# A change to a kernel

A Trainium2 kernel in raw Bass. Each change is traced through the code before it is run; then its result is given, and at the end why.

## The inputs

The reference program's inputs, by name, type and shape:

~~~text
x: float32 [16, 256, 512]
ctx_1024: float32 [16, 256, 256]
fside_BxSx2_0: float32 [16, 256, 2]
g_xattn: float32 [1]
g_ffn: float32 [1]
L0_xattn_Wq: float32 [512, 512]
L0_xattn_Wkv: float32 [256, 1024]
L0_xattn_Wout: float32 [512, 512]
L0_xattn_bout: float32 [512]
L0_ffn_gate_w: float32 [512, 8]
L0_ffn_up_w: float32 [512, 2048]
L0_ffn_down_w: float32 [2048, 512]
L0_ffn_expert_weight: float32 [512, 512]
L0_ffn_ln_gamma: float32 [512]
L0_ffn_ln_beta: float32 [512]
~~~

## The kernel

This version passes the check below. Parts that the changes do not touch are left out, as marked.

~~~python
from contextlib import ExitStack
import numpy as np
import concourse.bass as bass
from concourse import mybir
from concourse.alu_op_type import AluOpType as ALU
F32 = mybir.dt.float32
F32R = mybir.dt.float32r
ACT = mybir.ActivationFunctionType
AX = mybir.AxisListType
P = 128
B, S, D = 16, 256, 512
CD = 256
NH, HD = 32, 16
# ... lines 14 to 18 left out
ANG = POS * HALF
TT = S // P
KC = D // P
CC = CD // P
NT = B * TT
STEPS = NH // 2
GROUPS = NH // 4
SCALE = 1.0 / float(np.sqrt(HD))
# ... lines 27 to 30 left out
INC = 16
Q_PARTS = (0, 1, 0)
K_PARTS = (0, 0, 1)
ROWS_A = 3 * HD
ROWS_B = ROWS_A + 2
STACK_DMAS = len(Q_PARTS) * 2
HALF_ROWS = P // 2
PAIR = P // (4 * HD)
PASSES = ((0, 0), (1, 0), (0, 1))
DELAY = 3
SCHEDULE = {
    0: ("X0", "a10"),
    1: ("K0",),
    2: ("Q0<", "a01"),
    3: ("m1", "Q0"),
# ... lines 46 to 50 left out
    9: ("kT1", "O0"),
    10: ("qT0",),
    11: ("aT1", "V1"),
    12: ("m0", "qT1"),
    13: ("O1",),
    14: ("V0",),
    15: ("a00",),
}
BANK = {
    "X0": "P", "Q0": "P", "X1": "P", "Q1": "P", "qT0": "P", "qT1": "P", "V0": "P",
    "K0": "M", "m1": "M", "kT0": "M", "K1": "M", "kT1": "M", "V1": "M", "m0": "M", "a00": "M",
    "a10": "T", "a01": "T", "a11": "T", "aT0": "T", "O0": "T", "aT1": "T", "O1": "T",
}
LAG = {
    "X0": 2, "Q0": 2, "X1": 2, "Q1": 2, "qT0": 2, "qT1": 2, "K0": 2, "kT0": 2, "K1": 2, "kT1": 2,
    "m0": 1, "V1": 1, "V0": 1, "m1": 0, "a00": 0,
    "a10": -1, "a01": -1, "a11": -1, "aT0": -1, "O0": -1, "aT1": -1, "O1": -1,
# ... lines 68 to 77 stand in the diff
TWO_STEP = ("X0", "X1", "qT0", "qT1", "kT0", "kT1", "aT0", "aT1", "m0", "m1")
ROPES = ("K0", "Q0", "K1", "Q1")
A_JOBS = ("a00", "a10", "a01", "a11")
X_AT = (6, 8, 10, 12)
LOOP_FROM = 2
def live(name, i):
    return not isinstance(i, int) or (2 if LAG[name] == 2 else 0) <= i + LAG[name] < B
def names_at(i, s):
    return FIRST.get(s, ()) if isinstance(i, int) and i == -1 else SCHEDULE[s]
def opened(name, b):
    return isinstance(b, int) and (name, b) in OPENING
def first_maxima(b, u):
    return isinstance(b, int) and b == 0 and u < STEPS - DELAY
def before(names, i):
    if isinstance(i, int):
        return sum(live(x, j) for j in range(-2, i) for x in names)
    return before(names, LOOP_FROM) + len(names) * (i - LOOP_FROM)
def number(name, b, two_step=False):
    i = b - LAG[name]
    names = [x for x in ORDER[BANK[name]] if not two_step or x in TWO_STEP]
    return before(names, i) + sum(live(x, i) for x in names[:names.index(name) + 1])
def total(bank):
    return sum(B - (2 if LAG[x] == 2 else 0) for x in ORDER[bank])
def last_logits(b, s):
    return isinstance(b, int) and b == B - 1 and s >= DELAY
def some(count):
    return not isinstance(count, int) or count > 0
def within(b):
    return not isinstance(b, int) or 0 <= b < B
def flamingo_gated(nc, x, ctxT, posT, g_x, g_f, wq, wkv, wout, bout, gate, up, down, wexp, gamma, beta, out):
# ... lines 108 to 110 left out
    x1_d = nc.dram_tensor("x1_scratch", [NT, P, D], F32, kind="Internal").ap()
    with ExitStack() as stack:
        def sem(name):
            return stack.enter_context(nc.semaphore(name))
# ... lines 115 to 121 left out
        pT = bank("pT", [P, 512])
        acc = [pA[:, 0, :], pA[:, 1, :], pB[:, 0, :], pB[:, 1, :]]
        opening_banks = [pP[:, :], pM[:, :], pT[:, :], pA[:, 0, :], pA[:, 1, :], pB[:, 0, :], pB[:, 1, :]]
        pU = [pO[:, :], pP[:, :]]
        pE = pT[:, :]
# ... lines 127 to 130 left out
        ident = keep("ident", [P, P])
# ... lines 132 to 140 left out
        def sb1(name, shape, dt=F32):
            return first.enter_context(nc.sbuf_tensor(name, shape, dt))
        wq_s = [sb1(f"wq{i}", [P, KC, D], F32R) for i in range(2)]
        wk_s = [sb1(f"wk{i}", [P, CC, D], F32R) for i in range(2)]
        wv_s = [sb1(f"wv{i}", [P, CC, D], F32R) for i in range(2)]
        st_q, st_k = [None, None], [None, None]
        st_q[0] = sb1("stq0", [P, STEPS, S], F32R)
        st_k[0] = sb1("stk0", [P, STEPS, S], F32R)
        qT = [sb1(f"qT{i}", [P, KC, S], F32R) for i in range(2)]
        kT = [sb1(f"kT{i}", [P, KC, S], F32R) for i in range(2)]
        ctx_raw = sb1("ctx_raw", [P, CC, S])
        ctx_s = [[sb1(f"ctx{i}{j}", [P, CC, S], F32R) for j in range(2)] for i in range(2)]
        xin = [sb1(f"xin{i}", [P, D]) for i in range(2)]
        xn = sb1("xn", [P, D])
# ... lines 155 to 161 stand in the diff
        st_k[1] = sb1("stk1", [P, STEPS, S], F32R)
        probs = sb1("probs", [P, 4, 2, TT, S])
        v_s = [sb1(f"v{i}", [P, TT, NH, HD + 1]) for i in range(2)]
        wo_s = [sb1(f"wo{i}", [P, KC, D], F32R) for i in range(2)]
        av_s = sb1("av_s", [P, GROUPS, S])
        attn = [sb1(f"attn{t}", [P, D]) for t in range(TT)]
        rden = [sb1(f"rden{i}", [P, NH // 2]) for i in range(2)]
        aT = [sb1(f"aT{i}", [P, KC, P], F32R) for i in range(2)]
        xres = [sb1(f"xres{i}", [P, D]) for i in range(2)]
        gbout = sb1("gbout", [P, D])
# ... lines 172 to 177 stand in the diff
        raw1 += [attn[0][:], attn[1][:], xres[0][:], xres[1][:]]
# ... lines 179 to 184 stand in the diff
        sin_a = av_s[:, 3, 0:NT * ANG].rearrange("p (n k) -> p n k", k=ANG)
        cos_a = av_s[:, 4, 0:NT * ANG].rearrange("p (n k) -> p n k", k=ANG)
        first.close()
        second = ExitStack()
        def sb2(name, shape, dt=F32):
            return second.enter_context(nc.sbuf_tensor(name, shape, dt))
        up_s = [sb2(f"up{i}", [P, KC, INTER], F32R) for i in range(2)]
        fT = [None, None]
        fT[0] = [sb2(f"fT0{j}", [P, KC, BLK], F32R) for j in range(2)]
        gt_s = sb2("gt", [P, KC, 2 * NEXP], F32R)
        gt_raw = sb2("gt_raw", [P, KC, NEXP])
        fx = sb2("fx", [P, D])
        gl = fx[0:2 * NEXP, :]
        fres = [sb2(f"fres{k}", [P, D]) for k in range(2)]
        y_s = sb2("y_s", [P, UT, D])
        g_gamma = sb2("g_gamma", [P, D])
        g_beta = sb2("g_beta", [P, D])
# ... lines 202 to 204 left out
        dn_s = [sb2(f"dn{i}", [P, MC, D], F32R) for i in range(2)]
        ex_s = [sb2(f"ex{i}", [P, KC, D], F32R) for i in range(2)]
        fT[1] = [sb2(f"fT1{j}", [P, KC, BLK], F32R) for j in range(2)]
        glT = sb2("glT", [P, UT, NEXP])
# ... lines 209 to 211 left out
        W1 = 2 * KC + 2 * CC
# ... lines 213 to 238 left out
        mv_made = sem("mv_made")
        ve_made = sem("ve_made")
        rstd_made = sem("rstd_made")
        xn_made = sem("xn_made")
        p_done = sem("p_done")
        p_taken = sem("p_taken")
# ... lines 245 to 250 stand in the diff
        m_taken = sem("m_taken")
        m_hi = sem("m_hi")
        m_in = sem("m_in")
        b_done = sem("b_done")
        exp_done = sem("exp_done")
        av_done = sem("av_done")
# ... lines 257 to 262 left out
        res_made = sem("res_made")
# ... lines 264 to 274 left out
        x_done = sem("x_done")
        x_taken = sem("x_taken")
# ... lines 277 to 295 left out
        for c in range(CC):
            chunks.append((wkv[c * P:(c + 1) * P, 0:D], wk_s, c))
        for c in range(KC):
            chunks.append((wq[c * P:(c + 1) * P, :], wq_s, c))
        for c in range(CC):
            chunks.append((wkv[c * P:(c + 1) * P, D:2 * D], wv_s, c))
        for c in range(KC):
            chunks.append((wout[c * P:(c + 1) * P, :], wo_s, c))
# ... lines 304 to 309 stand in the diff
            return done[BANK[name]], number(name, b)
        def taken_of(name, b):
            if opened(name, b):
                return o_taken, OPENING.index((name, b)) + 1
            return taken[BANK[name]], number(name, b)
        up_d = up.rearrange("(c p) n -> p c n", p=P)
        ffn_chunks = [("up", m) for m in range(4)]
        for m in range(MC):
            ffn_chunks.append(("dn", m))
            if m + 4 < MC:
                ffn_chunks.append(("up", m + 4))
            if m >= 8 and m < 8 + KC:
                ffn_chunks.append(("ex", m - 8))
# ... lines 323 to 327 left out
        def planned(plan, i, s):
            return plan.get((i, s)) if isinstance(i, int) else None
# ... lines 330 to 338 left out
        def raw2(k, key):
            r = y_s[:, k % 4, :]
            return r.rearrange("p (c n) -> p c n", c=KC) if key[0] == "up" else r
# ... lines 342 to 352 left out
        def _(sp):
            def load_x(b, t):
                n = b * TT + t
                if some(n - 1):
# ... lines 357 to 359 left out
            def load_ctx(b):
                if some(b):
                    sp.wait_ge(ctx_split, 2 * b)
                alone(sp)
                sp.dma_start(ctx_raw[:], ctx_d[b]).then_inc(ctx_in, INC)
            def load_stack(b, par, half, x):
                if some((b - 2) * STEPS + 8 * (half + 1)):
# ... lines 367 to 373 stand in the diff
                    for q in range(2):
# ... lines 375 to 381 stand in the diff
                    for q in range(2):
                        row = 64 * q + ROWS_A + part
                        sp.dma_start(st_q[par][row:row + 1, 8 * half:8 * half + 8, :].bitcast(F32),
                                     mT[part][q:NH // 2:2, :].bitcast(F32)).then_inc(m_in, INC)
            def load_residual(bt):
                for t in range(TT):
                    n = bt * TT + t
                    if some(bt):
                        sp.wait_ge(x1_out[t], INC * bt)
                    if isinstance(bt, int) and bt == 0:
                        sp.wait_ge(w_lo, W1 - CC - 2)
# ... lines 393 to 398 left out
            def iteration(i, par):
                if isinstance(i, int) and i < 0:
                    return
                b2, b1, bt = i + 2, i + 1, i - 1
                ending = isinstance(i, int) and i == B - 1
                if within(b1) and not opened("kT1", b1):
                    load_stack(b1, (par + 1) % 2, 1, "k")
                    load_stack(b1, (par + 1) % 2, 1, "q")
# ... lines 407 to 419 left out
                if within(b2):
                    load_stack(b2, par % 2, 0, "k")
                if within(b1):
                    load_max(b1, (par + 1) % 2, 0)
                if within(b2):
                    load_stack(b2, par % 2, 0, "q")
# ... lines 426 to 432 left out
                if k >= W1 + 4:
                    sp.wait_ge(f_lo, k - W1 - 3)
                sp.dma_start(raw2(k, key), ffn_chunk(key)[0]).then_inc(f_raw[k % 4], INC)
            def first_loads():
                sp.wait_ge(b_done, STEPS * (B - 1))
                sp.wait_ge(roped, len(ROPES) * B)
# ... lines 439 to 445 stand in the diff
                sp.dma_start(g_gamma[:], gamma.partition_broadcast(P)).then_inc(f_small, INC)
                sp.dma_start(g_beta[:], beta.partition_broadcast(P)).then_inc(f_small, INC)
                sp.dma_start(gt_raw[:], gate.rearrange("(c p) e -> p c e", p=P)).then_inc(f_small, INC)
                for u in range(UT):
                    sp.dma_start(first_fx[u][:], x1_d[u]).then_inc(first_in[u], INC)
                for key in ffn_chunks[:4]:
# ... lines 452 to 454 left out
            load_raw(0, CC)
            load_ctx(0)
            load_x(0, 1)
            load_raw(CC, EARLY)
            sp.wait_ge(ones_made, 1)
            for i in range(2):
                for q in range(2):
                    row = 64 * q + ROWS_A
                    sp.dma_start(st_k[i][row:row + 2, :, :].bitcast(F32),
                                 ones[row:row + 2, :].unsqueeze(1).to_broadcast([2, STEPS, S])).then_inc(k_ones, INC)
            load_x(1, 0)
            load_ctx(1)
            sp.dma_start(g_att[:], g_x.partition_broadcast(P)).then_inc(small_in, INC)
            sp.dma_start(g_ffn[:], g_f.partition_broadcast(P)).then_inc(small_in, INC)
            sp.dma_start(gbout[:], bout.partition_broadcast(P)).then_inc(small_in, INC)
# ... lines 470 to 485 stand in the diff
                load_w(key)
            def next_fx(j, u):
                sp.wait_ge(x_done, (UT + 2) * (j + 1) + u if u else (UT + 2) * (j + 1))
                alone(sp)
                sp.dma_start(fx[:], x1_d[(j + 1) * UT + u]).then_inc(fx_in, INC)
            def fblock(j, first_block=False, last=False):
# ... lines 492 to 504 left out
                if first_block:
                    for m in range(MC):
                        if m + 2 in X_AT:
                            next_fx(j, X_AT.index(m + 2))
# ... lines 509 to 526 left out
        def _(pool):
            nc.gpsimd.memset(ident[:], 0.0).then_inc(ident_made, 1)
# ... lines 529 to 534 left out
            nc.gpsimd.affine_select(out=ident[:], in_=ident[:], compare_op=ALU.not_equal, fill=1.0, base=0,
                                    pattern=[[-1, P]], channel_multiplier=1).then_inc(ident_made, 1)
            def inv_std(count):
                pool.wait_ge(mv_made, count)
                if some(count - 1):
                    pool.wait_ge(rstd_made, count - 1)
                alone(pool)
                nc.gpsimd.tensor_scalar_add(var_eps[:], meanvar[:, 1:2], EPS).then_inc(ve_made, 1)
                pool.wait_ge(ve_made, count)
                nc.gpsimd.tensor_tensor(rstd[:], var_eps[:], neg_half[:], ALU.pow).then_inc(rstd_made, 1)
# ... lines 545 to 551 stand in the diff
                if some(b - 1):
                    pool.wait_ge(done[BANK["V0"]], number("V0", b - 2))
                alone(pool)
                nc.gpsimd.tensor_copy(hi[:], ctx_raw[:]).then_inc(ctx_split, 1)
                pool.wait_ge(ctx_split, 2 * b + 1)
                nc.gpsimd.tensor_tensor(lo[:], ctx_raw[:], hi[:].bitcast(F32), ALU.subtract).then_inc(ctx_split, 1)
            def iteration(i, par):
                b2, bt = i + 2, i - 1
                prepares = within(b2) and not opened("K0", b2)
                if prepares:
                    inv_std(b2 * TT + 2)
                    rope_sum(b2, "K0")
                if within(bt):
                    if isinstance(i, int) and bt == 0:
                        pool.wait_ge(bias_made, 1)
                    for t in range(TT):
                        pool.wait_ge(res_in[t], INC * (bt + 1))
                        nc.gpsimd.tensor_tensor(xres[t][:], xres[t][:], gbout[:], ALU.add).then_inc(res_made, 1)
                if prepares:
                    for name in ROPES[1:]:
# ... lines 572 to 575 left out
                if isinstance(i, int) and i == B - 1:
                    for u in range(UT):
                        inv_std(NT + u + 1)
            def split_weights(low, high):
                for k in range(low, high):
                    pool.wait_ge(w_hi, k + 1)
                    _, dst, c = chunks[k]
                    nc.gpsimd.tensor_tensor(dst[1][:, c, :], raw1[k], dst[0][:, c, :].bitcast(F32),
# ... lines 584 to 591 stand in the diff
            inv_std(3)
            rope_sum(0, "K1")
            rope_sum(0, "Q1")
            inv_std(4)
            rope_sum(1, "K0")
            split_weights(EARLY, EARLY + CC)
            for name in ROPES[1:]:
                rope_sum(1, name)
            split_weights(EARLY + CC, W1)
            phase1(pool, iteration, ahead=1)
            iteration(B, B)
            def ffn_inv_std(count):
                inv_std(NT + count)
            def for_output(j, u, count):
                r = fres[u % 2]
                pool.wait_ge(fres_in[u % 2], INC * (2 * j + u // 2 + 1))
                nc.gpsimd.tensor_tensor(r[:], r[:], g_beta[:], ALU.add).then_inc(fres_made, 1)
                ffn_inv_std(count)
# ... lines 610 to 626 left out
        def _(act):
            def round_weights(low, high):
                for k in range(low, high):
                    act.wait_ge(w_raw[k], INC)
                    nc.scalar.copy(chunks[k][1][0][:, chunks[k][2], :], raw1[k]).then_inc(w_hi, 1)
# ... lines 632 to 635 left out
            def job(name, i, par):
# ... lines 637 to 639 left out
                psum = {"P": pP, "M": pM, "T": pT}[bank]
                evacuate(name, b, par, psum[:, :], taken[bank] if name[0] == "V" else hi_made[bank])
            def evacuate(name, b, par, psum, made):
                t = int(name[-1])
                act.wait_ge(*done_of(name, b))
                turned_psum = psum.rearrange("p (c s) -> p c s", c=KC)
                cut = slice(t * P, (t + 1) * P)
                if name[0] == "V":
                    if some(b - 1):
                        act.wait_ge(av_done, GROUPS * (b - 1))
                    nc.scalar.copy(v_s[par][:, t, :, 0:HD],
                                   psum.rearrange("p (h e) -> p h e", h=NH)).then_inc(made, 1)
                elif name[0] == "m":
                    if some(2 * b + t):
                        act.wait_ge(m_in, 4 * INC * (2 * b + t))
                    nc.scalar.copy(mT[0][:], psum[0:NH // 2, 0:S]).then_inc(made, 1)
                elif name[0] == "X":
                    nc.scalar.copy(xnT[0][:], turned_psum).then_inc(made, 1)
# ... lines 658 to 671 stand in the diff
                    freed = "a10" if g < GROUPS // 2 else "a11"
                    act.wait_ge(done[BANK[freed]], number(freed, b - 1))
                nc.scalar.copy(av_s[:, g, :], pO[:, 0:S]).then_inc(av_taken, 1)
            def split(key):
                k = chunk_no[key]
                act.wait_ge(f_raw[k % 4], INC * ((k - W1) // 4 + 1))
                nc.scalar.copy(ffn_chunk(key)[1][0], raw2(k, key)).then_inc(w_hi, 1)
            def turned(j, par, u):
                act.wait_ge(x_done, (UT + 2) * j + u + 1)
                src = pX0 if isinstance(j, int) and j == 0 else pX
                nc.scalar.copy(fT[par][0][:, :, u * P:(u + 1) * P],
                               src.rearrange("p (c s) -> p c s", c=KC)).then_inc(x_hi, 1)
            def iteration(i, par):
                for s in range(STEPS):
                    for name in names_at(i, s - 1) if s else names_at(i - 1, STEPS - 1):
                        if name[-1] != "<":
                            job(name, i if s else i - 1, par if s else par + 1)
# ... lines 689 to 694 stand in the diff
                        psum = pA if last_logits(i, s) and s % 2 else pB
                        nc.scalar.activation(probs[:, s % 4, :, :, :].rearrange("p a b s -> p a (b s)"),
                                             psum[:, :, :], ACT.Exp).then_inc(exp_done, 1)
                    if s % 2 == 0 and s and within(i):
                        take_av(i, s // 2 - 1)
                    elif s == 0 and within(i - 1):
# ... lines 701 to 705 left out
                if isinstance(i, int) and i == B - 1:
                    take_av(B - 1, GROUPS - 1)
                    act.wait_ge(f_small, 3 * INC)
                    nc.scalar.copy(gt_s[:, :, 0:NEXP], gt_raw[:]).then_inc(gt_hi, 1)
                    for key in ffn_chunks[4:ahead_w]:
                        split(key)
            act.wait_ge(consts_made, 1)
            nc.scalar.activation(warm[:], neg_half[:], ACT.Sin)
            round_weights(0, CC)
            for n, (name, b) in enumerate(OPENING):
# ... lines 716 to 729 stand in the diff
            phase1(act, iteration)
            def fblock(j, par, first_block=False, last=False):
                for m in range(MC):
                    a = MC * j + m
                    act.wait_ge(u_done, a + 1)
                    if some(a - 1):
# ... lines 736 to 740 left out
                    elif some(UT * j):
                        act.wait_ge(tile_done, UT * j)
                    nc.scalar.activation(hid[m % 2][0][:], relu[m % 2][:], ACT.Square).then_inc(hid_hi, 1)
                    if m == 1:
                        act.wait_ge(x_done, (UT + 2) * j + UT + 1)
                        nc.scalar.copy(gl, pX[0:2 * NEXP, :]).then_inc(x_taken, 1)
                    if not last and m in X_AT:
                        turned(j + 1, (par + 1) % 2, X_AT.index(m))
# ... lines 749 to 758 left out
            def expert_out(j, par, u):
                act.wait_ge(e_done, UT * j + u + 1)
                act.wait_ge(route_made, j + 1)
                if isinstance(j, int) and j == 0:
# ... lines 763 to 765 left out
                nc.scalar.activation(y_s[:, u, :], pE, ACT.Copy,
                                     scale=route[par % 2][:, u:u + 1]).then_inc(e_taken, 1)
# ... lines 768 to 773 left out
        def _(pe):
# ... lines 775 to 777 left out
            def product(dst, lhs, rhs, chunks_, half=None):
                low = chunks_ // 2 if half == 1 else 0
                high = chunks_ // 2 if half == 0 else chunks_
                for c in range(low, high):
                    for a, w in PASSES:
                        last = nc.tensor.matmul(dst, lhs(a, c), rhs(w, c), start=(c == 0 and (a, w) == PASSES[0]),
                                                stop=(c == chunks_ - 1 and (a, w) == PASSES[-1]))
                return last
            def turn(dst, src):
                for c in range(KC):
                    last = nc.tensor.transpose(dst[:, c * P:(c + 1) * P], src(c), ident[:])
                return last
            def job(name, i, par):
                name, half = (name[:-1], 0) if name[-1] == "<" else (name, 1 if name in CUT else None)
# ... lines 792 to 794 left out
                psum = {"P": pP, "M": pM, "T": pT}[bank]
                if half != 1:
                    if isinstance(b, int) and b == 0 and name in split_before:
                        pe.wait_ge(w_lo, split_before[name])
                    if some(number(name, b) - 1):
                        pe.wait_ge(taken[bank], number(name, b) - 1)
# ... lines 801 to 809 stand in the diff
                        pe.wait_ge(wk_lo, CC + 2)
                        pe.wait_ge(w_lo, split_before["Q0"])
                    if n >= banks:
                        pe.wait_ge(o_taken, n - banks + 1)
                    if name[0] == "Q":
                        pe.wait_ge(*taken_of("X" + name[-1], b))
                    compute(name, b, b, opening_banks[n % banks]).then_inc(o_done, 1)
                pe.wait_ge(o_taken, len(OPENING))
            def compute(name, b, par, psum, half=None):
# ... lines 819 to 822 left out
                elif name[0] == "Q":
                    last = product(psum, lambda a, c: xnT[a][:, c, :], lambda w, c: wq_s[w][:, c, :], KC, half)
                elif name[0] == "K":
                    pe.wait_ge(ctx_split, 2 * b + 2)
                    last = product(psum, lambda a, c: ctx_s[par][a][:, c, t * P:(t + 1) * P],
                                   lambda w, c: wk_s[w][:, c, :], CC, half)
                elif name[0] == "V":
                    last = product(psum, lambda a, c: ctx_s[par][a][:, c, t * P:(t + 1) * P],
                                   lambda w, c: wv_s[w][:, c, :], CC, half)
                elif name[0] == "O":
                    last = product(psum, lambda a, c: aT[a][:, c, :], lambda w, c: wo_s[w][:, c, :], KC, half)
                elif name[0] in "qk":
                    rope = name[0].upper() + name[-1]
                    pe.wait_ge(roped, len(ROPES) * b + ROPES.index(rope) + 1)
                    last = turn(psum, lambda c: rot_of(rope, b)[:, c * P:(c + 1) * P])
                elif name[0] == "m":
                    pe.wait_ge(max_done, STEPS * b + 8 * (t + 1))
                    for u in range(TT):
                        last = nc.tensor.transpose(psum[0:NH // 2, u * P:(u + 1) * P],
                                                   mneg[par][:, u, t * 16:(t + 1) * 16], ident[:])
                elif name[:2] == "aT":
                    last = turn(psum, lambda c: attn[t][:, c * P:(c + 1) * P])
                else:
                    u = int(name[1])
                    pe.wait_ge(av_taken, GROUPS * b + GROUPS // 2 * (t + 1))
                    last = turn(psum, lambda c: av_s[:, GROUPS // 2 * t + c, u * P:(u + 1) * P])
                return last
# ... lines 850 to 856 stand in the diff
                    pe.wait_ge(max_done, STEPS * b + s - (1 if two else 0))
                psum = pB if two and s % 2 else pA
                for t in range(TT):
                    for q in range(2):
                        rows = slice(64 * q, 64 * q + ROWS_A)
                        last = nc.tensor.matmul(psum[:, q, t * S:(t + 1) * S], st_q[par][rows, s, t * P:(t + 1) * P],
                                                st_k[par][rows, s, :], start=True, stop=True)
                last.then_inc(a_done, 1)
            def logits_b(b, par, s):
# ... lines 866 to 868 left out
                if two and s == DELAY:
                    pe.wait_ge(max_done, STEPS * B)
                elif some(STEPS * b + s):
                    pe.wait_ge(exp_done, STEPS * b + s - (1 if two else 0))
                psum = pA if two and s % 2 else pB
                for t in range(TT):
                    for q in range(2):
                        rows = slice(64 * q, 64 * q + ROWS_B)
                        last = nc.tensor.matmul(psum[:, q, t * S:(t + 1) * S], st_k[par][rows, s, t * P:(t + 1) * P],
                                                st_q[par][rows, s, :], start=True, stop=True)
                last.then_inc(b_done, 1)
            def times_v(b, par, g):
                pe.wait_ge(exp_done, STEPS * b + 2 * g + 2)
                if g == 0:
                    pe.wait_ge(taken[BANK["V0"]], number("V0", b))
                if some(GROUPS * b + g):
                    pe.wait_ge(av_taken, GROUPS * b + g)
                for t in range(TT):
                    for j in range(4):
                        last = nc.tensor.matmul(pO[32 * j:32 * j + HD + 1, 0:S], v_s[par][:, t, 4 * g + j, :],
                                                probs[:, (2 * g + j // 2) % 4, j % 2, t, :],
                                                start=(t == 0), stop=(t == TT - 1))
                last.then_inc(av_done, 1)
            def turned(j, u):
                n = UT * j + u
                pe.wait_ge(fxn_made, n + 1)
                start = isinstance(j, int) and j == 0
                if start and u == 0:
                    pe.wait_ge(p_taken, total("P"))
                if some((UT + 2) * j + u):
# ... lines 899 to 901 left out
            def iteration(i, par):
                for s in range(STEPS):
                    if s >= DELAY and within(i + 1):
                        logits_a(i + 1, (par + 1) % 2, s - DELAY)
                    elif s < DELAY and within(i):
                        logits_a(i, par % 2, STEPS - DELAY + s)
                    if within(i):
                        logits_b(i, par % 2, s)
                    if s % 2 == 0 and s and within(i):
                        times_v(i, par % 2, s // 2 - 1)
                    elif s == 0 and within(i - 1):
# ... lines 913 to 918 stand in the diff
            phase1(pe, iteration)
            def routing(j, par):
                pe.wait_ge(x_taken, (UT + 2) * j + UT)
                for c in range(KC):
                    for w in range(2):
                        last = nc.tensor.matmul(pX[0:2 * NEXP, :], gt_s[:, c, :], fT[par][w][:, c, :],
                                                start=(c == 0 and w == 0), stop=(c == KC - 1 and w == 1))
                last.then_inc(x_done, 1)
            def routing_turned(j):
                pe.wait_ge(x_taken, (UT + 2) * j + UT + 1)
                alone(pe)
                for u in range(UT):
                    last = nc.tensor.transpose(pX[:, 2 * u * NEXP:2 * (u + 1) * NEXP], gl[:, u * P:(u + 1) * P],
                                               ident[0:2 * NEXP, 0:2 * NEXP])
                last.then_inc(x_done, 1)
            def hidden(j, par, m, first_block):
                a = MC * j + m
                if some(a - 1):
# ... lines 937 to 941 left out
                product(pU[m % 2], lambda x_, c: up_s[x_][:, c, m * P:(m + 1) * P],
                        lambda w, c: fT[par][w][:, c, :], KC).then_inc(u_done, 1)
            def shared(j, chunks_, first_block, tiles=range(UT)):
                pe.wait_ge(hid_lo, MC * j + chunks_[-1] + 1)
                if chunks_[0] == 0 and some(UT * j):
# ... lines 947 to 958 left out
            def expert(j, par, u, first_block):
                if first_block:
                    pe.wait_ge(f_lo, chunk_no["ex", KC - 1] - W1 + 1)
                if first_block and u == 0:
                    pe.wait_ge(t_taken, total("T"))
                if some(UT * j + u):
                    pe.wait_ge(e_taken, UT * j + u)
                product(pE, lambda a, c: fT[par][a][:, c, u * P:(u + 1) * P], lambda w, c: ex_s[w][:, c, :],
                        KC).then_inc(e_done, 1)
            def fblock(j, par, first_block=False, last=False):
                for m in range(MC):
# ... lines 970 to 992 left out
                    if not last and m in X_AT:
                        turned(j + 1, X_AT.index(m))
# ... lines 995 to 1004 left out
        def _(dve):
            nc.vector.memset(pO[:, :], 0.0).then_inc(o_zeroed, 1)
            def split_weights(low, high):
                for k in range(low, high):
                    dve.wait_ge(w_hi, k + 1)
                    _, dst, c = chunks[k]
                    nc.vector.tensor_tensor(dst[1][:, c, :], raw1[k], dst[0][:, c, :].bitcast(F32),
                                            ALU.subtract).then_inc(wk_lo, 1)
# ... lines 1013 to 1018 left out
            def turns_and_rest():
# ... lines 1020 to 1023 left out
                nc.vector.tensor_scalar(turns, ang, 1.0 / two_pi, round_to, ALU.mult, ALU.add).then_inc(setup, 1)
                dve.wait_ge(setup, 2)
                nc.vector.tensor_scalar(turns, turns, -round_to, None, ALU.add).then_inc(setup, 1)
                for k, part in enumerate((hi_pi, two_pi - hi_pi)):
                    dve.wait_ge(setup, 3 + k)
                    nc.vector.scalar_tensor_tensor(ang, turns, -part, ang, ALU.mult, ALU.add).then_inc(setup, 1)
# ... lines 1030 to 1035 left out
                nc.vector.tensor_scalar(turns, turns, float(np.pi) / 2, None, ALU.add).then_inc(setup, 1)
            def mean_var(src, count):
                if some(count - 1):
                    dve.wait_ge(mv_made, count - 1)
                nc.vector.bn_stats(stats[:], src).then_inc(st_made, 1)
                dve.wait_ge(st_made, count)
                if some(count - 1):
                    dve.wait_ge(rstd_made, count - 1)
                alone(dve)
                nc.vector.bn_aggr(meanvar[:], stats[:]).then_inc(mv_made, 1)
            def normalise(dst, src, count):
                dve.wait_ge(rstd_made, count)
                return nc.vector.tensor_scalar(dst, src, meanvar[:, 0:1], rstd[:, 0:1], ALU.subtract, ALU.mult)
            def job(name, i):
# ... lines 1050 to 1052 left out
                psum = {"P": pP, "M": pM, "T": pT}[bank]
# ... lines 1054 to 1058 left out
            def evacuate(name, b, psum, freed):
                turned_psum = psum.rearrange("p (c s) -> p c s", c=KC)
                t = int(name[-1])
                cut = slice(t * P, (t + 1) * P)
                n = TT * b + t
                if name[0] == "X":
# ... lines 1065 to 1073 stand in the diff
                    xv = psum.rearrange("p (h w e) -> p h w e", w=2, e=ANG * PAIR)
                    def table(a):
                        return a[:, bass.ds(n, 1), :, :, :].rearrange("p n w k l -> p n w (k l)").to_broadcast(xv.shape)
# ... lines 1077 to 1085 stand in the diff
                                            ALU.subtract).then_inc(freed, 1)
                elif name[:2] == "aT":
                    nc.vector.tensor_tensor(aT[1][:], turned_psum, aT[0][:].bitcast(F32),
                                            ALU.subtract).then_inc(freed, 1)
                elif name[0] == "O":
                    dve.wait_ge(res_made, n + 1)
                    nc.vector.scalar_tensor_tensor(xres[t][:], psum, g_att[:, 0:1], xres[t][:],
                                                   ALU.mult, ALU.add).then_inc(freed, 1)
                else:
                    u = int(name[1])
                    heads = psum.rearrange("p (h e) -> p h e", e=32)
                    c = len(A_JOBS) * b + A_JOBS.index(name)
                    r = rden[A_JOBS.index(name) % 2]
                    nc.vector.reciprocal(r[:], heads[:, :, HD]).then_inc(rd_made, 1)
                    dve.wait_ge(rd_made, c + 1)
                    nc.vector.tensor_tensor(
                        attn[u][:, t * D // 2:(t + 1) * D // 2].rearrange("p (h e) -> p h e", e=HD),
                        heads[:, :, 0:HD], r[:].unsqueeze(2).to_broadcast([P, NH // 2, HD]),
                        ALU.mult).then_inc(freed, 1)
            def split(key):
                k = chunk_no[key]
                dve.wait_ge(w_hi, k + 1)
                hi, lo = ffn_chunk(key)[1]
                nc.vector.tensor_tensor(lo, raw2(k, key), hi.bitcast(F32), ALU.subtract).then_inc(f_lo, 1)
            def norm_in(n, count):
                tile = first_fx[n] if isinstance(n, int) and n < UT else fx
                if tile is fx and not (isinstance(n, int) and n == 0):
# ... lines 1113 to 1115 left out
                mean_var(tile[:], NT + count)
                normalise(tile[:], tile[:], NT + count).then_inc(fxn_made, 1)
            def turned(j, par, u):
                dve.wait_ge(x_hi, UT * j + u + 1)
                cut = slice(u * P, (u + 1) * P)
                src = pX0 if isinstance(j, int) and j == 0 else pX
                nc.vector.tensor_tensor(fT[par][1][:, :, cut], src.rearrange("p (c s) -> p c s", c=KC),
                                        fT[par][0][:, :, cut].bitcast(F32), ALU.subtract).then_inc(x_taken, 1)
# ... lines 1124 to 1134 left out
            def ln_apply(b, t):
                if some(TT * b + t):
                    freed, of = ("X0", b) if t else ("X1", b - 1)
# ... lines 1138 to 1146 left out
            def iteration(i, par):
                for s in range(STEPS):
                    if s >= DELAY and within(i + 1):
                        maxima(i + 1, (par + 1) % 2, s - DELAY)
                    elif s < DELAY and within(i):
                        maxima(i, par % 2, STEPS - DELAY + s)
# ... lines 1153 to 1155 left out
                    first = isinstance(i, int) and i == -1
# ... lines 1157 to 1178 left out
            split_weights(0, CC)
            two_step = 0
            for n, (name, b) in enumerate(OPENING):
# ... lines 1182 to 1186 left out
                evacuate(name, b, opening_banks[n % len(opening_banks)], o_taken)
                if (name, b) == ("X0", 0):
                    split_weights(CC, CC + 2)
                    ln_statistics(0, 1)
                    dve.wait_ge(tables, 2)
                elif (name, b) == ("K0", 0):
# ... lines 1193 to 1197 left out
                elif (name, b) == ("X0", 1):
                    ln_statistics(1, 1)
                elif (name, b) == ("qT0", 0):
# ... lines 1201 to 1206 left out
            def sum_y(j, tiles=range(UT)):
                for u in tiles:
                    dve.wait_ge(tile_done, UT * j + u + 1)
                    dve.wait_ge(e_taken, UT * j + u + 1)
                    nc.vector.tensor_tensor(y_s[:, u, :], acc[u], y_s[:, u, :], ALU.add).then_inc(y_made, 1)
            def norm_y(j, u, count):
# ... lines 1213 to 1215 left out
                mean_var(y, NT + count)
                dve.wait_ge(mv_made, NT + count)
# ... lines 1218 to 1220 left out
                dve.wait_ge(rstd_made, NT + count)
                dve.wait_ge(fres_made, n + 1)
                nc.vector.scalar_tensor_tensor(y, y, rstd[:, 0:1], fres[u % 2][:], ALU.mult,
                                               ALU.add).then_inc(out_made, 1)
            def fblock(j, par, first_block=False, last=False):
# ... lines 1226 to 1228 left out
                for m in range(MC):
# ... lines 1230 to 1240 left out
                    if m == 3:
                        dve.wait_ge(x_done, (UT + 2) * j + UT + 2)
                        halves = pX[:, 0:2 * UT * NEXP].rearrange("p (u w e) -> p u e w", u=UT, w=2)
                        nc.vector.tensor_reduce(glT[:], halves, AX.X, ALU.add).then_inc(x_taken, 1)
# ... lines 1245 to 1250 left out
                        nc.vector.tensor_tensor(route[par % 2][:], top[:, :, 0], top[:, :, 1],
                                                ALU.add).then_inc(route_made, 1)
                    if not first_block and m < UT:
                        norm_y(j - 1, m, done + m + 1)
                    if not last and m + 1 in X_AT:
                        u = X_AT.index(m + 1)
                        norm_in(UT * (j + 1) + u, done + UT + u + 1)
                    if not last and m in X_AT:
                        turned(j + 1, (par + 1) % 2, X_AT.index(m))
# ... lines 1260 to 1282 left out
def kernel(**inputs):
# ... lines 1284 to 1286 left out
    def by_slot(w):
        w = w.reshape(w.shape[0], 2, PAIR, KC, 2, HD // 2, 2)
        return w.transpose(0, 3, 1, 4, 6, 5, 2).reshape(w.shape[0], D)
    wkv = a["L0_xattn_Wkv"]
    pos = a["fside_BxSx2_0"].reshape(NT, P, POS)
    arrays = {
# ... lines 1293 to 1298 left out
        "wkv": np.concatenate([by_slot(wkv[:, :D]), wkv[:, D:]], axis=1),
# ... lines 1300 to 1312 left out
    out = nc.dram_tensor("out", (B, S, D), F32, kind="ExternalOutput").ap()
# ... lines 1314 to 1316 left out
~~~

## The check

Each version is built for the chip and then run in the instruction-level simulator with its race detector on. The run must end, and the outputs must be finite and agree with the reference within bounds. A version can fail by a data race, a semaphore race, a deadlock, NaN or inf, wrong values, a read of memory that it has not written, or a refusal by the build. The simulator fills memory that was never written with NaN and refuses most reads of bytes that still belong to an earlier tile. The race detector takes semaphore waits and drains, with what follows from them, as order. Queue order serves between TensorE's matmuls and transposes, except in the row-tile case below; on another engine it does not order a compute instruction's write after an earlier compute instruction's read, whatever the distance. It also counts as data races, when nothing orders them, two engines on one PSUM bank and 32-partition quadrant, reads included; two matmuls from different row tiles of one tiling mode into one bank and quadrant; and two Pool instructions in which different Q7 cores both read or both write the same 16 partitions, the cores being counted from each operand's start partition. A wait on an engine's compute instruction covers its earlier compute instructions. Most reads of SBUF or PSUM bytes last written under another tensor's name are refused, padding included.

## Change 1, to the kernel above

~~~diff
--- before.py
+++ after.py
@@ -68,10 +68,12 @@
 }
 OPENING = (
     ("X0", 0), ("K0", 0), ("Q0", 0), ("X1", 0), ("kT0", 0), ("K1", 0), ("Q1", 0),
-    ("X0", 1), ("qT0", 0), ("K0", 1), ("kT1", 0), ("qT1", 0), ("Q0", 1),
+    ("X0", 1), ("qT0", 0), ("kT1", 0), ("qT1", 0), ("K0", 1), ("Q0", 1),
     ("X1", 1), ("kT0", 1), ("K1", 1), ("Q1", 1), ("kT1", 1), ("qT0", 1), ("qT1", 1),
 )
-FIRST = {0: ("V1",), 2: ("V0",), 11: ("m0",)}
+AWAKE = {("X0", 0): 22, ("K0", 0): 28, ("Q0", 0): 8}
+FIRST = {5: ("V1",), 7: ("V0",), 11: ("m0",)}
+AWAKE_FIRST = 5
 ORDER = {bank: [x for s in sorted(SCHEDULE) for x in SCHEDULE[s] if x[-1] != "<" and BANK[x] == bank]
          for bank in "PMT"}
 CUT = [x[:-1] for names in SCHEDULE.values() for x in names if x[-1] == "<"]
@@ -155,7 +157,7 @@
         xnT = [sb1(f"xnT{i}", [P, KC, P], F32R) for i in range(2)]
         rot_q0 = sb1("rot_q0", [P, D])
         rot_k = sb1("rot_k", [P, D])
-        rot2 = sb1("rot2", [P, D])
+        rot2 = [sb1("rot20", [P, D])]
         mT = [sb1(f"mT{i}", [NH // 2, S], F32R) for i in range(2)]
         rot_q1 = sb1("rot_q1", [P, D])
         st_q[1] = sb1("stq1", [P, STEPS, S], F32R)
@@ -172,6 +174,7 @@
         mneg = [sb1(f"mneg{i}", [P, TT, NH]) for i in range(2)]
         cos_t = sb1("cos_t", [P, NT, 2, ANG, PAIR])
         sin_t = sb1("sin_t", [P, NT, 2, ANG, PAIR])
+        rot2.append(sb1("rot21", [P, D]))
         rot = {"Q0": rot_q0, "Q1": rot_q1, "K0": rot_k, "K1": rot_k}
         ones = st_q[1][:, 0, :].bitcast(F32)
         raw1 = [probs[:, k // 2, k % 2, :, :].rearrange("p t s -> p (t s)") for k in range(8)]
@@ -179,6 +182,12 @@
         rot_k1 = raw1[0]
         def rot_of(name, b):
             return rot_k1 if opened(name, b) and name == "K1" else rot[name][:]
+        k1T = [probs[:, 1 + k, :, :, :].rearrange("p q t s -> p (q t) s").bitcast(F32R) for k in range(2)]
+        q1T = [av_s[:, KC * k:KC * (k + 1), :].bitcast(F32R) for k in range(2)]
+        def turned_tiles(x, b):
+            if opened(x + "T1", b) and b == 1:
+                return q1T if x == "q" else k1T
+            return [a[:] for a in (qT if x == "q" else kT)]
         pos_s = av_s[:, 0, 0:NT * POS].rearrange("p (n a) -> p n a", a=POS)
         ang = av_s[:, 1, 0:NT * ANG].rearrange("p (n a j) -> p n a j", a=POS, j=HALF)
         turns = av_s[:, 2, 0:NT * ANG].rearrange("p (n a j) -> p n a j", a=POS, j=HALF)
@@ -245,6 +254,7 @@
         p_hi = sem("p_hi")
         roped = sem("roped")
         st_in = {x: [sem(f"st_in_{x}{h}") for h in range(2)] for x in "qk"}
+        second_in = {x: [sem(f"second_in_{x}{h}") for h in range(2)] for x in "qk"}
         a_done = sem("a_done")
         max_done = sem("max_done")
         m_done = sem("m_done")
@@ -304,6 +314,10 @@
         assert len(chunks) == W1
         EARLY = CC + KC
         split_before = {"Q0": KC - 2, "V1": EARLY - 2, "O0": W1 - CC - 2}
+        def stack_in(x, half, b):
+            if opened(x + "T1", b) and b == 1:
+                return second_in[x][half], STACK_DMAS * INC
+            return st_in[x][half], STACK_DMAS * INC * (1 if isinstance(b, int) and b == 0 else b)
         def done_of(name, b):
             if opened(name, b):
                 return o_done, OPENING.index((name, b)) + 1
@@ -367,7 +381,7 @@
                     sp.wait_ge(b_done, (b - 2) * STEPS + 8 * (half + 1))
                     alone(sp)
                 slots = slice(8 * half, 8 * half + 8)
-                dst, src, parts = (st_q[par], qT, Q_PARTS) if x == "q" else (st_k[par], kT, K_PARTS)
+                dst, parts, src = ((st_q[par], Q_PARTS) if x == "q" else (st_k[par], K_PARTS)) + (turned_tiles(x, b),)
                 sp.wait_ge(*taken_of(x + "T1", b))
                 alone(sp)
                 for r, part in enumerate(parts):
@@ -375,7 +389,7 @@
                         row, low = 64 * q + r, HALF_ROWS * half + PAIR * HD * q
                         sp.dma_start(dst[row:row + ROWS_A - r:len(parts), slots, :].rearrange("d (l c) s -> d l (c s)", c=KC).bitcast(F32),
                                      src[part][low:low + PAIR * HD, :, :].rearrange("p c s -> p (c s)").bitcast(F32)
-                                     ).then_inc(st_in[x][half], INC)
+                                     ).then_inc(stack_in(x, half, b)[0], INC)
             def load_max(b, par, half):
                 sp.wait_ge(taken[BANK[f"m{half}"]], number(f"m{half}", b))
                 for part in range(2):
@@ -439,7 +453,7 @@
                 sp.wait_ge(taken[BANK["qT1"]], number("qT1", B - 1))
                 for x in "qk":
                     for half in range(2):
-                        sp.wait_ge(st_in[x][half], STACK_DMAS * INC * B)
+                        sp.wait_ge(*stack_in(x, half, B - 1))
                 sp.wait_ge(taken[BANK["V0"]], number("V0", B - 1))
                 for t in range(TT):
                     sp.wait_ge(x1_out[t], INC * (BLK // S))
@@ -470,16 +484,17 @@
             load_raw(EARLY, W1)
             load_x(1, 1)
             sp.wait_ge(k_ones, 4 * INC)
-            for x in "kq":
-                for half in range(2):
+            for half in range(2):
+                for x in "kq":
                     load_stack(0, 0, half, x)
             load_x(2, 0)
             load_x(2, 1)
             load_ctx(2)
             for x in "kq":
-                for half in range(2):
-                    load_stack(1, 1, half, x)
+                load_stack(1, 1, 0, x)
             load_max(0, 0, 0)
+            for x in "kq":
+                load_stack(1, 1, 1, x)
             phase1(sp, iteration, ahead=1)
             load_residual(B - 1)
             for key in ffn_chunks[4:8]:
@@ -545,7 +560,7 @@
             def rope_sum(b, name):
                 pool.wait_ge(*taken_of(name, b))
                 t1 = rot_of(name, b)
-                nc.gpsimd.tensor_tensor(t1, t1, rot2[:], ALU.add).then_inc(roped, 1)
+                nc.gpsimd.tensor_tensor(t1, t1, rot2[ROPES.index(name) % 2][:], ALU.add).then_inc(roped, 1)
             def split_ctx(b, par):
                 pool.wait_ge(ctx_in, INC * (b + 1))
                 hi, lo = ctx_s[par]
@@ -584,8 +599,8 @@
                                             ALU.subtract).then_inc(w_lo, 1)
             inv_std(1)
             split_ctx(0, 0)
+            split_weights(CC + 2, EARLY)
             inv_std(2)
-            split_weights(CC + 2, EARLY)
             rope_sum(0, "K0")
             split_ctx(1, 1)
             rope_sum(0, "Q0")
@@ -658,14 +673,15 @@
                 elif name[0] == "a":
                     nc.scalar.copy(aT[0][:], turned_psum).then_inc(made, 1)
                 else:
-                    if some(b) and t == 0:
+                    if some(b) and t == 0 and not opened(name, b):
                         for half in range(2):
-                            act.wait_ge(st_in[name[0]][half], STACK_DMAS * INC * b)
+                            act.wait_ge(*stack_in(name[0], half, b - 1))
                             alone(act)
+                    hi = turned_tiles(name[0], b)[0]
                     if name[0] == "q":
-                        nc.scalar.mul(qT[0][:, :, cut], turned_psum, SCALE).then_inc(made, 1)
+                        nc.scalar.mul(hi[:, :, cut], turned_psum, SCALE).then_inc(made, 1)
                     else:
-                        nc.scalar.copy(kT[0][:, :, cut], turned_psum).then_inc(made, 1)
+                        nc.scalar.copy(hi[:, :, cut], turned_psum).then_inc(made, 1)
             def take_av(b, g):
                 act.wait_ge(av_done, GROUPS * b + g + 1)
                 if some(b):
@@ -689,6 +705,9 @@
                     if within(i):
                         if isinstance(i, int) and i == 0 and s == 0:
                             act.wait_ge(w_lo, W1 - CC - 2)
+                            for x in "kq":
+                                for half in range(2):
+                                    act.wait_ge(*stack_in(x, half, 1))
                         act.wait_ge(b_done, STEPS * i + s + 1)
                         if some(GROUPS * i + s // 2 - 1):
                             act.wait_ge(av_done, GROUPS * i + s // 2 - 1)
@@ -716,14 +735,13 @@
                 if name in TWO_STEP:
                     evacuate(name, b, b, opening_banks[n % len(opening_banks)], o_hi)
                 if n == 0:
-                    round_weights(CC, CC + 2)
+                    round_weights(CC, EARLY)
                     angle, turn = (a.rearrange("p n a j -> p n (a j)").unsqueeze(3).to_broadcast([P, NT, ANG, PAIR])
                                    for a in (ang, turns))
                     act.wait_ge(setup, 8)
                     for side, sign in enumerate((-1.0, 1.0)):
                         nc.scalar.activation(cos_t[:, :, side, :, :], turn, ACT.Sin)
                         nc.scalar.activation(sin_t[:, :, side, :, :], angle, ACT.Sin, scale=sign).then_inc(tables, 1)
-                    round_weights(CC + 2, EARLY)
                 if (name, b) == ("kT0", 0):
                     round_weights(EARLY, W1)
             later_setup()
@@ -801,9 +819,13 @@
                 last = compute(name, b, par, psum[:, :], half)
                 if half != 0:
                     last.then_inc(done[bank], 1)
+            def keep_awake(count, dst=opening_banks[-1]):
+                for _ in range(count):
+                    nc.tensor.transpose(dst[:, 0:P], ident[:], ident[:])
             def opening():
                 banks = len(opening_banks)
                 for n, (name, b) in enumerate(OPENING):
+                    keep_awake(AWAKE.get((name, b), 0))
                     if (name, b) == ("K0", 0):
                         pe.wait_ge(wk_lo, CC)
                     if (name, b) == ("Q0", 0):
@@ -850,7 +872,7 @@
             def logits_a(b, par, s):
                 if s % 8 == 0:
                     for x in "kq":
-                        pe.wait_ge(st_in[x][s // 8], INC * STACK_DMAS * (b + 1))
+                        pe.wait_ge(*stack_in(x, s // 8, b))
                         alone(pe)
                 two = first_maxima(b, s)
                 if some(STEPS * b + s - (1 if two else 0)):
@@ -913,6 +935,8 @@
                         times_v(i - 1, (par + 1) % 2, GROUPS - 1)
                     for name in names_at(i, s):
                         job(name, i, par)
+                    if isinstance(i, int) and i == -1 and s >= DELAY:
+                        keep_awake(AWAKE_FIRST, pT)
                     if planned(tile_at, i, s) is not None:
                         turned(0, planned(tile_at, i, s))
             opening()
@@ -1065,9 +1089,9 @@
                     nc.vector.tensor_tensor(xnT[1][:], turned_psum, xnT[0][:].bitcast(F32),
                                             ALU.subtract).then_inc(freed, 1)
                 elif name[0] in "qk":
-                    src, scale = (qT, SCALE) if name[0] == "q" else (kT, 1.0)
-                    nc.vector.scalar_tensor_tensor(src[1][:, :, cut], turned_psum, scale,
-                                                   src[0][:, :, cut].bitcast(F32),
+                    hi, lo = turned_tiles(name[0], b)
+                    nc.vector.scalar_tensor_tensor(lo[:, :, cut], turned_psum, SCALE if name[0] == "q" else 1.0,
+                                                   hi[:, :, cut].bitcast(F32),
                                                    ALU.mult, ALU.subtract).then_inc(freed, 1)
                 elif name[0] in "QK":
                     r = ROPES.index(name)
@@ -1077,9 +1101,9 @@
                     def view(a):
                         return a.rearrange("p (h w e) -> p h w e", w=2, e=ANG * PAIR)
                     nc.vector.tensor_tensor(view(rot_of(name, b)), xv, table(cos_t), ALU.mult)
-                    if some(len(ROPES) * b + r):
-                        dve.wait_ge(roped, len(ROPES) * b + r)
-                    nc.vector.tensor_tensor(view(rot2[:]), xv[:, :, ::-1, :], table(sin_t),
+                    if some(len(ROPES) * b + r - 1):
+                        dve.wait_ge(roped, len(ROPES) * b + r - 1)
+                    nc.vector.tensor_tensor(view(rot2[r % 2][:]), xv[:, :, ::-1, :], table(sin_t),
                                             ALU.mult).then_inc(freed, 1)
                 elif name[0] == "m":
                     nc.vector.tensor_tensor(mT[1][:], psum[0:NH // 2, 0:S], mT[0][:].bitcast(F32),
~~~

### Trace

1. Hunks in order.
   - OPENING: ("K0",1) moves from place 9 to 11. FIRST's V1 and V0 move to s=5 and s=7. AWAKE counts are added.
   - `rot2` becomes a list; `rot21` (2 KiB) is allocated last in `first`.
   - `k1T` is probs slots 1 and 2; `q1T` is av_s groups 0-3 and 4-7; `turned_tiles` selects them for b=1.
   - Four `second_in` semaphores and `stack_in`.
   - load_stack takes its source from turned_tiles and its increment from stack_in; first_loads waits through stack_in.
   - SP: stack loads are reordered, and load_max(0,0,0) now precedes the half-1 loads of b=1.
   - Pool: rope_sum uses rot2[r%2]; split_weights(CC+2, EARLY) moves before inv_std(2).
   - ACT: evacuation targets and waits change, `second_in` waits are added at i=0, s=0, and round_weights(CC, EARLY) comes before the Sin tables.
   - PE: keep_awake transposes into pB[:,1,:] and pT; logits_a waits through stack_in.
   - DVE: lo targets change, and the roped wait is lowered by one.

2. Opening order. The new list is 0 X0,0; 1 K0,0; 2 Q0,0; 3 X1,0; 4 kT0,0; 5 K1,0; 6 Q1,0; 7 X0,1; 8 qT0,0; 9 kT1,0; 10 qT1,0; 11 K0,1; 12 Q0,1; 13 X1,1; 14 kT0,1; 15 K1,1; 16 Q1,1; 17 kT1,1; 18 qT0,1; 19 qT1,1. kT1,0 needs roped 3 and qT1,0 needs 4. Pool's printed order issues sums K1,0 and Q1,0 after places 5 and 6 are taken, then inv_std(4), then K0,1. inv_std(4) needs DVE's `ln_statistics(1, 1)`, after place 7. No cycle shows. Some DVE opening lines are left out.

3. Does K0,1 overwrite rot_k before it is read? Its last reader is kT0,0 at place 4, and DVE waits on o_done 12, which covers it. K1,1 reuses `rot_k1` after kT1,0 (9 < 15). Q0,1 comes after qT0,0 (8 < 12), and Q1,1 after qT1,0 (10 < 16). xnT: X1,1 at 13 overwrites after Q0,1 at 12 has read.

4. rot2. For rope number c=4b+r the slot is c%2, since four is even. The earlier user is c-2, whose sum makes roped c-1. `dve.wait_ge(roped, len(ROPES) * b + r - 1)` is exactly that; c=0 and 1 need none, and c=2 waits 1. The preceding cos product writes rot_of without a roped wait. In the steady loop K0 and K1 share rot_k; K1's DVE evacuation follows PE's K1, which follows kT0 in bank M's order, and kT0 itself waited on roped. That path orders Pool's sum as well.

5. Weights in k1T's bytes. Slots 1 and 2 are raw1[2..5], the wq chunks. DVE splits 2 and 3, Pool splits 4 and 5. Before Q0,0, PE runs `pe.wait_ge(wk_lo, CC + 2)` and the w_lo wait for 2. ACT writes k1T only after o_done 15, so all four raw reads precede it; the splits' w_hi waits cover ACT's own reads too. DVE's lo write follows o_hi.

6. q1T's bytes. ACT's Sin reads ang and turns in av_s 1 and 2, then ACT writes groups 0-3 at place 18. Is that write after read ordered? The sin_t activation increments tables, DVE has `dve.wait_ge(tables, 2)` after place 0, its later o_taken goes to PE, and PE's o_done returns to ACT. Yes. Setup reads on DVE precede setup 8 as far as printed; their full text is left out.

7. Reuse after the loads. exp first writes probs at i=0, s=0, and take_av first writes av_s at s=2. ACT first waits all four `stack_in(x, half, 1)` at 96, which is 6 DMAs of 16. Those DMAs read k1T and q1T, so the reads have ended. Names remain probs and av_s throughout, so no foreign-name read arises. rot_k1 in slot 0 was last read by kT1,1, which ACT waited on.

8. Counts: st_in gives b=0 → 96, b=2 → 192, b=15 → 1440. With b=1 diverted, 15 loads reach st_in, which gives 1440. A symbolic b gives 96·b, in agreement.

9. kT rewritten for b=2 waits only on second_in (b-1=1), while kT's last reader is the b=0 load. Does anything wait on that? PE's logits_a(0,0) and logits_a(0,8), at i=-1, waited on st_in 96 for both halves and both x. ACT's done wait for kT0,2 is on a later PE instruction at i=0. The same path covers qT.

10. SP reorder. load_max(0,0,0) needs m0 of b=0, at i=-1, s=11, which needs max_done 8 from logits_a(0,0..7), hence only b=0 stacks. ACT evacuates m0 at i=-1, s=12, before its second_in wait at i=0. The half-1 loads of b=1 follow, and PE first needs them at i=0, s=11. No cycle. `ones` lies in st_q[1], but `sp.wait_ge(k_ones, 4 * INC)` precedes every stack load.

11. Pool and ACT moves. Chunks 4 and 5 need w_hi 6; ACT now rounds 2..5 before waiting on setup 8, needing only load_raw(CC, EARLY), which SP issues without any table. Pool's inv_std(2) then waits on mv_made 2. No loop.

12. keep_awake. pB[:,1,:] is opening bank 6, first used at place 6; the dummy transposes come before places 0, 1 and 2, all on PE. In i=-1, pT is free after `pe.wait_ge(o_taken, len(OPENING))`, logits use pA and pB, and FIRST's jobs use M, P, M. a10 at i=0 would be b=-1, not live, so pT's next reader comes at i=1. Transposes are fp32 into fp32 PSUM, and nothing reads them. The 22 transposes before X0 need ident; the wait would stand in PE's first lines, 775-777, left out.

13. FIRST at 5 and 7. V1 precedes m0 in bank M's order, V0 is alone in P, and V0 is taken before times_v(0,0) at i=0, s=2. V1 waits on w_lo, which Pool supplies after rope_sum(1, "K0").

14. Space. The printed `first` tensors come to 213.1 KiB before and 215.1 after. The Trainium skill gives about 208 usable after scratch and 224 active; the passing kernel's 213.1 shows that the scratch figure does not bind here. The small kept tiles are left out, so no exact total can be formed; some KiB remain below 224. rot21 is last, so no other offset in `first` moves; its last sum is covered by `sp.wait_ge(roped, len(ROPES) * B)`.

15. Weighing: no fault was found. The riskiest new access is exp and take_av over probs and av_s while stack DMAs of b=1 read them; `act.wait_ge(*stack_in(x, half, 1))` closes it. What remains uncertain is the ident wait before the first transposes and the exact SBUF limit. The forecast is a pass.

Verdict before the run: it passes the check (chance of passing: 80 in 100).

### Result

The version passed the check. It also gave the right result on a Trainium2 chip.

## Why change 1 passed

A near version failed with a data race:

~~~text
RaceCondition: Single-core race (core 0)
WRITE(glT) without proper synchronization with prior op READ(gbout) which is Pool instruction #219, but this WRITE is only synchronized with Pool instructions through #218.
Prior Instruction I-2041 :  PL TensorTensor wait:S[res_in1]>=256 out=[dt.float32@xres1_set:[[512, 128], [1, 512]]] in=[dt.float32@xres1_set:[[512, 128], [1, 512]], dt.float32@gbout_set:[[512, 128], [1, 512]]] op=AluOpType.add  update:S[res_made]++1
Current Instruction I-15604 : DVE TensorReduce wait:S[x_done]>=6 out=[dt.float32@glT_set:[[32, 128], [1, 32]]] in=[dt.float32@pM_set:[[512, 128], [16, 4], [1, 8], [8, 2]]] op=AluOpType.add axis=AxisListType.X  update:S[x_taken]++1
~~~

From that version to this one:

~~~diff
--- before.py
+++ after.py
@@ -158,5 +158,5 @@
         rot_q0 = sb1("rot_q0", [P, D])
         rot_k = sb1("rot_k", [P, D])
-        rot2 = [sb1(f"rot2{i}", [P, D]) for i in range(2)]
+        rot2 = [sb1("rot20", [P, D])]
         mT = [sb1(f"mT{i}", [NH // 2, S], F32R) for i in range(2)]
         rot_q1 = sb1("rot_q1", [P, D])
@@ -175,4 +175,5 @@
         cos_t = sb1("cos_t", [P, NT, 2, ANG, PAIR])
         sin_t = sb1("sin_t", [P, NT, 2, ANG, PAIR])
+        rot2.append(sb1("rot21", [P, D]))
         rot = {"Q0": rot_q0, "Q1": rot_q1, "K0": rot_k, "K1": rot_k}
         ones = st_q[1][:, 0, :].bitcast(F32)
~~~

The easiest place to break was the address layout, not the new logic. `rot2` gains a second tile of 512 fp32, 2 KiB per partition. The buffers of `second` reuse the bytes of `first` after `first.close()`. The hand-written waits between the two phases that guard these reused bytes therefore fit one set of offsets.

The near version made both tiles where `rot2` stood: `rot2 = [sb1(f"rot2{i}", [P, D]) for i in range(2)]`. That pushed every later buffer of `first`, `gbout` among them, up by 2 KiB. DVE's `glT` write then met `gbout`: the message pairs it with Pool's read for `xres1`, and says DVE was ordered only through Pool #218, not #219.

This version keeps `rot20` in the old place and adds `rot2.append(sb1("rot21", [P, D]))` after `sin_t`. All earlier offsets stay those of the passing kernel. Only `rot21` occupies new bytes, and its Pool reads end before `sp.wait_ge(roped, len(ROPES) * B)` lets the second-phase loads start.

The rule comes from the message: reused bytes need an ordered last access, whatever the tensor's name. The printed wait `dve.wait_ge(res_made, n + 1)` would reach 32 at the last O1; why it did not order this write rests on lines left out. The exact offset of `glT` does too.

The trace in hindsight. The forecast was right. Step 14 decided it: "rot21 is last, so no other offset in `first` moves" is the fact that separates this version from the near one. It did not say that moved offsets would pair `glT` with `gbout`, and step 15 ranked probs and av_s under the stack DMAs as the riskiest access instead; its line, the `stack_in` wait, does close that.

Steps 6, 12 and 14 rested partly on left-out lines (setup reads, the ident wait, the kept tiles), and step 4's bank M order on unprinted `SCHEDULE` entries. The pass settles the doubts over the ident wait and the SBUF limit.

To carry over. When a change adds or enlarges a buffer in a region whose bytes a later phase reuses, check which later buffers shift and whether each new overlap still has a wait; a buffer added last leaves the earlier offsets alone and only its own bytes to check.
